# A change to a kernel

A Trainium2 kernel in raw Bass. Each change is traced through the code before it is run; then its result is given, and at the end why.

## The inputs

The reference program's inputs, by name, type and shape:

~~~text
x: float32 [4, 512, 256]
ctx_1024: float32 [4, 64, 256]
L0_xattn_Wv: float32 [256, 256]
L0_xattn_Wk: float32 [256, 256]
L0_xattn_Wq: float32 [256, 256]
L0_xattn_Wo: float32 [256, 256]
L0_xattn_bo: float32 [256]
L0_ffn_router_w: float32 [256, 8]
L0_ffn_router_b: float32 [8]
L0_ffn_w1: float32 [8, 256, 512]
L0_ffn_b1: float32 [8, 512]
L0_ffn_w2: float32 [8, 512, 256]
L0_ffn_b2: float32 [8, 256]
L0_ffn_sw1: float32 [2, 256, 512]
L0_ffn_sb1: float32 [2, 512]
L0_ffn_sw2: float32 [2, 512, 256]
L0_ffn_sb2: float32 [2, 256]
~~~

## The kernel

This version passes the check below. Parts that the changes do not touch are left out, as marked.

~~~python
import numpy as np
import concourse.bass as bass
from concourse import mybir
from contextlib import ExitStack
F32 = mybir.dt.float32
F32R = mybir.dt.float32r
BF16 = mybir.dt.bfloat16
I32 = mybir.dt.int32
U32 = mybir.dt.uint32
ALU = mybir.AluOpType
ACT = mybir.ActivationFunctionType
AX = mybir.AxisListType
P = 128
B, S, D = 4, 512, 256
TOK = B * S
NT = TOK // P
TPB = S // P
L = 64
NH, HD = 16, 16
C = D // P
HPC = P // HD
NJ = NH // 2
# ... lines 23 to 28 stand in the diff
XG_ROWS = FILL_ROW + P
TILES = (2 * TOK + NE * (P - 1)) // P
SKIP = 2 * TOK + 4096
def attention(nc, ios, keep, scratch):
    (x, ctx, Wv, Wk, Wq, Wo, bo, rw, rb, sb2) = ios
    p12, counts, metas = keep
    x1_d, xt_d, xg_d = scratch
    with ExitStack() as es:
        def sb(name, shape, dt=F32):
            return es.enter_context(nc.sbuf_tensor(name, shape, dt))
        def sem(name):
            return es.enter_context(nc.semaphore(name))
        xres = sb("xres", [P, NT, D])
        wraw = sb("wraw", [P, 4, C, D])
        craw = sb("craw", [P, C, D])
        WT = sb("WT", [P, 4, C, D])
        ctxT = sb("ctxT", [P, C, B * L])
        ctxT2 = sb("ctxT2", [P, C, B, 2, L])
        KT = sb("KT", [P, C, B, L])
        Vsb = sb("Vsb", [P, B, D])
        Kbd = sb("Kbd", [P, 2, C, HPC, L])
        Vbd = sb("Vbd", [P, 2, NJ, P])
        maskK = sb("maskK", [P, HPC])
        maskV = sb("maskV", [P, 4, HPC])
        ident = sb("ident", [P, P])
        tri = sb("tri", [P, P], BF16)
        ones = sb("ones", [P, P], BF16)
        bo_bc = sb("bo_bc", [P, D])
        rb_bc = sb("rb_bc", [P, NE])
        sb2_bc = sb("sb2_bc", [P, NSH, D])
        sbh = sb("sbh", [P, D])
        rws = sb("rws", [P, C, NE])
        iota8 = sb("iota8", [P, NE])
        ebase = sb("ebase", [P, NE])
        ids = sb("ids", [P, 2, NT], I32)
        half = sb("half", [P, 1])
# ... lines 65 to 68 left out
        st2 = sb("st2", [P, NT, 6])
        mv2 = sb("mv2", [P, NT, 2])
        ve2 = sb("ve2", [P, NT])
# ... lines 72 to 74 left out
        QT = sb("QT", [P, 2, C, P])
# ... lines 76 to 79 left out
        PT = sb("PT", [P, 2, NJ, P])
        OT = sb("OT", [P, 2, C, P])
        x1 = sb("x1", [P, 2, D])
        x1s = sb("x1s", [P, 2, D])
        rows = sb("rows", [P, 2, 2, TPB, ROW])
        x2T = sb("x2T", [P, 2, C, P])
        gates = sb("gates", [P, TPB, NE])
# ... lines 87 to 90 left out
        ohs = sb("ohs", [P, NT, NE], BF16)
        ohc = sb("ohc", [P, TPB + 1, NE], BF16)
        gd = sb("gd", [P, TPB])
        ge = sb("ge", [P, TPB])
# ... lines 95 to 100 left out
        psS = es.enter_context(nc.psum_tensor("psS", [P, 2, C, 512], F32))
        psP = es.enter_context(nc.psum_tensor("psP", [P, NJ, P], F32))
        psA = es.enter_context(nc.psum_tensor("psA", [P, 512], F32))
        psD = es.enter_context(nc.psum_tensor("psD", [P, 512], F32))
        psW = psS[:, :, :, :].rearrange("p a c n -> p (a c) n")
        ld_w, ld_c, ld_small = sem("ld_w"), sem("ld_c"), sem("ld_small")
        ld_x = [sem(f"ld_x{b}") for b in range(B)]
# ... lines 108 to 111 left out
        kbd_ready, vbd_ready = sem("kbd_ready"), sem("vbd_ready")
        st1_done, mv1_done, ve1_done, rs1_done, xn_done = sem("st1_done"), sem("mv1_done"), sem("ve1_done"), sem("rs1_done"), sem("xn_done")
        xnt_psum, xnt_sb, qt_psum, qt_sb = sem("xnt_psum"), sem("xnt_sb"), sem("qt_psum"), sem("qt_sb")
        scores_done, max_done, shift_done, exp_done = sem("scores_done"), sem("max_done"), sem("shift_done"), sem("exp_done")
        sum_done, inv_done, probs_done = sem("sum_done"), sem("inv_done"), sem("probs_done")
        pt_psum, pt_sb, ot_psum, ot_sb = sem("pt_psum"), sem("pt_sb"), sem("ot_psum"), sem("ot_sb")
        att_psum, x1_done, x1s_done, x1_stored = sem("att_psum"), sem("x1_done"), sem("x1s_done"), [sem(f"x1_stored{i}") for i in range(2)]
        xbo_done, sbh_done, small_done = sem("xbo_done"), sem("sbh_done"), sem("small_done")
        st2_done, mv2_done, ve2_done, rs2_done, rows_done = sem("st2_done"), sem("mv2_done"), sem("ve2_done"), sem("rs2_done"), sem("rows_done")
        x2t_psum, x2t_sb, x2t_stored = sem("x2t_psum"), sem("x2t_sb"), [sem(f"x2t_stored{i}") for i in range(2)]
        gates_psum, gates_done = sem("gates_psum"), sem("gates_done")
        ids_done = sem("ids_done")
        route, gap_ready, exp2_done, ohs_ready, ranks_psum = sem("route"), sem("gap_ready"), sem("exp2_done"), sem("ohs_ready"), sem("ranks_psum")
        ranks_read, slots_ready, scattered, total_psum = sem("ranks_read"), sem("slots_ready"), [sem(f"scattered{i}") for i in range(2)], sem("total_psum")
        block = es.enter_context(nc.Block())
        @block.sync
        def _(sp):
            for m, w in enumerate((Wq, Wk, Wv, Wo)):
                sp.dma_start(wraw[:, m], w.rearrange("(c p) e -> p c e", p=P)).then_inc(ld_w, 16)
            for b in range(B):
                sp.dma_start(xres[:, b * TPB:(b + 1) * TPB], x[b].rearrange("(t p) d -> p t d", p=P)).then_inc(ld_x[b], 16)
            for g in range(NT):
                sp.wait_ge(x1s_done, g + 1)
                sp.dma_start(x1_d[g], x1s[:, g % 2]).then_inc(x1_stored[g % 2], 16)
                sp.wait_ge(x2t_sb, g + 1)
                sp.dma_start(xt_d[:, :, g * P:(g + 1) * P], x2T[:, g % 2]).then_inc(x2t_stored[g % 2], 16)
# ... lines 138 to 141 left out
        def _(pool):
# ... lines 143 to 145 left out
            pool.memset(tri[:], 1.0).then_inc(consts, 1)
            pool.memset(ones[:], 1.0).then_inc(consts, 1)
# ... lines 148 to 153 left out
            pool.affine_select(out=tri[:], in_=tri[:], compare_op=ALU.is_ge, fill=0.0, base=-1,
                               pattern=[[1, P]], channel_multiplier=-1).then_inc(consts, 1)
            pool.affine_select(out=maskK[:], in_=maskK[:], compare_op=ALU.is_ge, fill=0.0, base=0,
                               pattern=[[-HD, HPC]], channel_multiplier=1).then_inc(consts, 1)
            pool.affine_select(out=maskV[:], in_=maskV[:], compare_op=ALU.is_ge, fill=0.0, base=0,
                               pattern=[[2 * L, 4], [-L, HPC]], channel_multiplier=1).then_inc(consts, 1)
            pool.iota(iota8[:], pattern=[[1, NE]], base=0, channel_multiplier=0,
                      allow_small_or_imprecise_dtypes=True).then_inc(consts, 1)
            pool.iota(ebase[:], pattern=[[CAP, NE]], base=0, channel_multiplier=0,
                      allow_small_or_imprecise_dtypes=True).then_inc(consts, 1)
            pool.iota(ids[:, 0, :], pattern=[[P, NT]], base=0, channel_multiplier=1).then_inc(consts, 1)
            pool.iota(ids[:, 1, :], pattern=[[P, NT]], base=TOK, channel_multiplier=1).then_inc(consts, 1)
            pool.iota(filler[:, D:D + 1].bitcast(I32), pattern=[[0, 1]], base=SKIP, channel_multiplier=1).then_inc(consts, 1)
            pool.wait_ge(consts, 17)
            pool.affine_select(out=maskK[:], in_=maskK[:], compare_op=ALU.is_ge, fill=0.0, base=HD - 1,
                               pattern=[[HD, HPC]], channel_multiplier=-1).then_inc(consts, 1)
            pool.affine_select(out=maskV[:], in_=maskV[:], compare_op=ALU.is_ge, fill=0.0, base=L - 1,
                               pattern=[[-2 * L, 4], [L, HPC]], channel_multiplier=-1).then_inc(consts, 1)
            pool.dma_start(xg_d[FILL_ROW:FILL_ROW + P, :], filler[:]).then_inc(fillers, 16)
            pool.wait_ge(ld_small, 16 * 4)
            pool.tensor_tensor(out=sbh[:], in0=sb2_bc[:, 0], in1=sb2_bc[:, 1], op=ALU.add).then_inc(small_done, 1)
            pool.wait_ge(small_done, 1)
            pool.tensor_scalar(out=sbh[:], in0=sbh[:], scalar1=1.0 / NSH, scalar2=None, op0=ALU.mult).then_inc(small_done, 1)
            pool.wait_ge(small_done, 2)
            def k_diagonal(b):
                if b == 0:
                    pool.wait_ge(kv_sb, C)
                    pool.wait_ge(consts, 19)
                if b >= 2:
                    pool.wait_ge(scores_done, TPB * (b - 1))
                for c in range(C):
                    pool.tensor_tensor(out=Kbd[:, b % 2, c], in0=KT[:, c, b].unsqueeze(1).to_broadcast([P, HPC, L]),
                                       in1=maskK[:].unsqueeze(2).to_broadcast([P, HPC, L]), op=ALU.mult).then_inc(kbd_ready, 1)
            k_diagonal(0)
            def rstd1(g):
                pool.wait_ge(ve1_done, g + 1)
# ... lines 190 to 202 stand in the diff
                    g = s - 1
# ... lines 204 to 216 stand in the diff
                    pool.wait_ge(ids_done, b + 1)
                    pool.wait_ge(slots_ready, b + 1)
                    for t in range(TPB):
                        for k in range(2):
                            pool.indirect_dma_start(xg_d, bass.IndirectOffsetOnAxis(ap=slots[:, b % 2, k, t:t + 1], axis=0),
                                                    rows[:, b % 2, k, t, :], None).then_inc(scattered[b % 2], 16)
            for parity in range(2):
                pool.wait_ge(scattered[parity], 16 * NT)
            pool.wait_ge(fillers, 16)
        @block.scalar
        def _(act):
            nc.scalar.dma_start(craw[:], ctx.rearrange("(r b) k e -> (b k) r e", b=2)).then_inc(ld_c, 16)
            nc.scalar.dma_start(bo_bc[:], bo.partition_broadcast(P)).then_inc(ld_small, 16)
            nc.scalar.dma_start(rb_bc[:], rb.partition_broadcast(P)).then_inc(ld_small, 16)
            nc.scalar.dma_start(sb2_bc[:], sb2.partition_broadcast(P)).then_inc(ld_small, 16)
            nc.scalar.dma_start(rws[:], rw.rearrange("(c p) e -> p c e", p=P)).then_inc(ld_small, 16)
            for m in range(4):
                act.wait_ge(wt_psum, m + 1)
                nc.scalar.activation(WT[:, m], psW[:, m].rearrange("p (c f) -> p c f", c=C), ACT.Copy).then_inc(wt_sb, 1)
            act.wait_ge(ctxt_psum, 1)
            nc.scalar.activation(ctxT[:], psA[:, :].rearrange("p (c n) -> p c n", c=C), ACT.Copy).then_inc(ctxt_sb, 1)
            for c in range(C):
                nc.scalar.activation(ctxT2[:, c], psA[:, c * 256:(c + 1) * 256].rearrange("p (b k) -> p b k", b=B).unsqueeze(2).to_broadcast([P, B, 2, L]),
                                     ACT.Copy).then_inc(ctxt_sb, 1)
            act.wait_ge(kv_psum, 1)
            nc.scalar.activation(KT[:, 0], psP[:, 0:2].rearrange("p a (b k) -> p (a b) k", k=L), ACT.Copy, scale=float(HD) ** -0.5).then_inc(kv_sb, 1)
            nc.scalar.activation(KT[:, 1], psP[:, 4:6].rearrange("p a (b k) -> p (a b) k", k=L), ACT.Copy, scale=float(HD) ** -0.5).then_inc(kv_sb, 1)
            act.wait_ge(kv_psum, 2)
            nc.scalar.activation(Vsb[:], psW[:, :, 0:D], ACT.Copy).then_inc(kv_sb, 1)
            def xnt_evac(g):
                act.wait_ge(xnt_psum, g + 1)
                if g >= 2:
                    act.wait_ge(qt_psum, g - 1)
                nc.scalar.activation(xnT[:, g % 2], psA[:, 0:D].rearrange("p (c n) -> p c n", c=C), ACT.Copy).then_inc(xnt_sb, 1)
            def qt_evac(g):
                act.wait_ge(qt_psum, g + 1)
                if g >= 2:
                    act.wait_ge(scores_done, g - 1)
# ... lines 255 to 289 stand in the diff
            def stats(g):
                b = g // TPB
                if g % TPB == 0:
                    dve.wait_ge(ld_x[b], 16)
                nc.vector.bn_stats(st1[:, g], xres[:, g]).then_inc(st1_done, 1)
            def norm1(g):
                dve.wait_ge(rs1_done, g + 1)
                if g >= 2:
                    dve.wait_ge(xnt_psum, g - 1)
                nc.vector.tensor_scalar(out=xn[:, g % 2], in0=xres[:, g], scalar1=mv1[:, g, 0:1], scalar2=rs1[:, g:g + 1],
                                        op0=ALU.subtract, op1=ALU.mult).then_inc(xn_done, 1)
            def aggregate(g):
                dve.wait_ge(st1_done, g + 1)
# ... lines 303 to 309 stand in the diff
            norm1(0)
            norm1(1)
            def v_diagonal(b):
                if b == 0:
                    dve.wait_ge(kv_sb, C + 1)
                    dve.wait_ge(consts, 19)
                if b >= 2:
                    dve.wait_ge(ot_psum, TPB * (b - 1))
                for c in range(C):
                    nc.vector.tensor_tensor(out=Vbd[:, b % 2, 4 * c:4 * c + 4].rearrange("p j (h d) -> p j h d", d=HD),
                                            in0=Vsb[:, b, c * P:(c + 1) * P].rearrange("p (h d) -> p h d", d=HD).unsqueeze(1).to_broadcast([P, 4, HPC, HD]),
                                            in1=maskV[:].unsqueeze(3).to_broadcast([P, 4, HPC, HD]), op=ALU.mult).then_inc(vbd_ready, 1)
            v_diagonal(0)
            routed = [0]
            def chain(ins):
                routed[0] += 1
                ins.then_inc(route, 1)
                dve.wait_ge(route, routed[0])
            chain(nc.vector.memset(ohc[:, 0], 0.0))
            def choose(b):
                dve.wait_ge(gates_done, TPB * (b + 1))
                for t in range(TPB):
                    ins = nc.vector.max(out=top[:, t], in_=gates[:, t])
                chain(ins)
                for t in range(TPB):
                    ins = nc.vector.max_index(out=topi[:, t], in_max=top[:, t], in_values=gates[:, t])
                chain(ins)
                nc.vector.tensor_tensor(out=gd[:], in0=top[:, :, 1], in1=top[:, :, 0], op=ALU.subtract).then_inc(gap_ready, 1)
                chain(nc.vector.tensor_copy(topf[:].rearrange("p k t -> p t k"), topi[:, :, 0:2]))
                for k in range(2):
                    ins = nc.vector.tensor_tensor(out=oh[:, k], in0=iota8[:].unsqueeze(1).to_broadcast([P, TPB, NE]),
                                                  in1=topf[:, k].unsqueeze(2).to_broadcast([P, TPB, NE]), op=ALU.is_equal)
                chain(ins)
                chain(nc.vector.tensor_tensor(out=ohs[:, b * TPB:(b + 1) * TPB], in0=oh[:, 0], in1=oh[:, 1], op=ALU.add))
                for t in range(TPB):
                    ins = nc.vector.tensor_tensor(out=ohc[:, t + 1], in0=ohc[:, t], in1=ohs[:, b * TPB + t], op=ALU.add)
                    if t < TPB - 1:
                        chain(ins)
                ins.then_inc(ohs_ready, 1)
            def place(b):
                dve.wait_ge(ranks_psum, b + 1)
                nc.vector.tensor_tensor(out=rk[:], in0=psD[:, 384:384 + TPB * NE].rearrange("p (t e) -> p t e", e=NE),
                                        in1=ebase[:].unsqueeze(1).to_broadcast([P, TPB, NE]), op=ALU.add).then_inc(ranks_read, 1)
                dve.wait_ge(ranks_read, b + 1)
                for k in range(2):
                    ins = nc.vector.tensor_tensor(out=pk[:, k], in0=oh[:, k], in1=rk[:], op=ALU.mult)
                chain(ins)
                chain(nc.vector.reduce_sum(slotf[:], pk[:], axis=AX.X))
                if b >= 2:
                    dve.wait_ge(scattered[b % 2], 16 * 2 * TPB * (b // 2))
                nc.vector.tensor_copy(slots[:, b % 2], slotf[:]).then_inc(slots_ready, 1)
                dve.wait_ge(exp2_done, b + 1)
                chain(nc.vector.tensor_scalar(out=ge1[:], in0=ge[:], scalar1=1.0, scalar2=None, op0=ALU.add))
                chain(nc.vector.reciprocal(p12[:, 0, b * TPB:(b + 1) * TPB], ge1[:]))
# ... lines 364 to 386 stand in the diff
                        dve.wait_ge(x1s_done, g - 1)
                    nc.vector.tensor_tensor(out=x1[:, g % 2], in0=psD[:, 0:D], in1=xres[:, g], op=ALU.add).then_inc(x1_done, 1)
                if s < NT:
                    if s >= 3:
                        dve.wait_ge(pt_psum, s - 2)
# ... lines 392 to 407 stand in the diff
                        dve.wait_ge(scattered[b % 2], 16 * 2 * TPB * (b // 2))
# ... lines 409 to 431 stand in the diff
        def _(pe):
            pe.wait_ge(consts, 17)
            pe.wait_ge(ld_w, 16 * 4)
            for m in range(4):
                for c in range(C):
                    for f in range(C):
                        last = nc.tensor.transpose(psW[:, m, c * D + f * P:c * D + (f + 1) * P], wraw[:, m, f, c * P:(c + 1) * P], ident[:])
                last.then_inc(wt_psum, 1)
            pe.wait_ge(ld_c, 16)
            for c in range(C):
                for r in range(C):
                    last = nc.tensor.transpose(psA[:, c * 256 + r * P:c * 256 + (r + 1) * P], craw[:, r, c * P:(c + 1) * P], ident[:])
            last.then_inc(ctxt_psum, 1)
            pe.wait_ge(ctxt_sb, 1 + C)
            pe.wait_ge(wt_sb, 4)
            for f in range(C):
                for c in range(C):
                    last = nc.tensor.matmul(psP[:, 4 * f:4 * f + 2].rearrange("p a n -> p (a n)"), WT[:, 1, c, f * P:(f + 1) * P], ctxT[:, c],
                                            start=(c == 0), stop=(c == C - 1))
            last.then_inc(kv_psum, 1)
            for b in range(B):
                for c in range(C):
                    last = nc.tensor.matmul(psW[:, b, 0:D], ctxT2[:, c, b].rearrange("p a k -> p (a k)"), WT[:, 2, c],
                                            start=(c == 0), stop=(c == C - 1))
            last.then_inc(kv_psum, 1)
            def xn_transpose(g):
                pe.wait_ge(xn_done, g + 1)
                for c in range(C):
                    last = nc.tensor.transpose(psA[:, c * P:(c + 1) * P], xn[:, g % 2, c * P:(c + 1) * P], ident[:])
                last.then_inc(xnt_psum, 1)
            def queries(g):
                pe.wait_ge(xnt_sb, g + 1)
                for f in range(C):
                    for c in range(C):
                        last = nc.tensor.matmul(psA[:, D + f * P:D + (f + 1) * P], WT[:, 0, c, f * P:(f + 1) * P], xnT[:, g % 2, c],
                                                start=(c == 0), stop=(c == C - 1))
                last.then_inc(qt_psum, 1)
# ... lines 469 to 491 stand in the diff
                    if s % TPB == 0:
                        pe.wait_ge(kbd_ready, C * (b + 1))
                    pe.wait_ge(qt_sb, s + 1)
                    if s >= 2:
                        pe.wait_ge(shift_done, s - 1)
                    for c in range(C):
                        last = nc.tensor.matmul(psS[:, s % 2, c], QT[:, s % 2, c], Kbd[:, b % 2, c].rearrange("p h k -> p (h k)"),
                                                start=True, stop=True)
# ... lines 500 to 505 stand in the diff
                    if g >= 1:
                        pe.wait_ge(pt_sb, g)
# ... lines 508 to 553 stand in the diff
HALF = 256
NQ = TOK // HALF
def shared_experts(nc, ios, keep, scratch):
    (w1, w2, sw1, sb1, sw2) = ios
    w_hi, w_lo, counts, row_tab, exp_tab, tabs_ready = keep
    x1_d, xt_d, xg_d, acc_d = scratch
    with ExitStack() as es:
        def sb(name, shape, dt=F32):
            return es.enter_context(nc.sbuf_tensor(name, shape, dt))
        def sem(name):
            return es.enter_context(nc.semaphore(name))
        s_hi = sb("s_hi", [P, NSH, WPE], F32R)
        s_lo = sb("s_lo", [P, NSH, WPE], F32R)
        raw = sb("raw", [P, 2, WPE // 2])
        xt = sb("xt", [P, 2, C, HALF])
        xt_hi = sb("xt_hi", [P, 2, C, HALF], F32R)
        xt_lo = sb("xt_lo", [P, 2, C, HALF], F32R)
        g = sb("g", [P, 2, HALF])
        h_hi = sb("h_hi", [P, NSH, HC, HALF], F32R)
        h_lo = sb("h_lo", [P, NSH, HC, HALF], F32R)
        x1 = sb("x1b", [P, 2, D])
        acc = sb("accs", [P, 2, D])
        sb1T = sb("sb1T", [P, NSH, HC])
        filler = sb("filler2", [P, ROW])
        tile_f = sb("tile_f", [1, TILES])
        ntf = sb("ntf", [1, NE])
        nti = sb("nti", [1, 2, NE], I32)
        cum = sb("cum", [1, NE])
        onef = sb("onef", [1, NE])
        past = sb("past", [1, 2, NE, TILES])
        exp_f = sb("exp_f", [1, TILES])
        row_f = sb("row_f", [1, 3, TILES])
        fill_f = sb("fill_f", [1, 2, NE])
        fill_i = sb("fill_i", [1, NE], I32)
        psH = es.enter_context(nc.psum_tensor("psH", [P, 4, 512], F32))
        psY = es.enter_context(nc.psum_tensor("psY", [P, 4, 512], F32))
# ... lines 590 to 653 left out
        def _(act):
            nc.scalar.dma_start(sb1T[:], sb1.rearrange("s (p c) -> p s c", p=P)).then_inc(b1_in, 16)
            done = [0]
            def split(n):
                act.wait_ge(raw_in[n % 2], 16 * (n // 2 + 1))
                nc.scalar.activation(piece_target(0, n), raw[:, n % 2], ACT.Copy).then_inc(hi_done, 1)
            def x1_load(q):
                for u in range(2):
# ... lines 662 to 664 left out
                    nc.scalar.dma_start(x1[:, u], x1_d[t]).then_inc(x1_in[u], 16)
# ... lines 666 to 668 left out
            for q in range(NQ):
# ... lines 670 to 673 left out
                nc.scalar.activation(xt_hi[:, q % 2], xt[:, q % 2], ACT.Copy).then_inc(xhi_done, 1)
# ... lines 675 to 693 left out
        def _(dve):
# ... lines 695 to 701 left out
            chain(V.tensor_scalar(out=nti[:, 0], in0=counts[0:1, :], scalar1=float(P - 1), scalar2=None, op0=ALU.add))
            chain(V.tensor_scalar(out=nti[:, 1], in0=nti[:, 0], scalar1=P.bit_length() - 1, scalar2=None, op0=ALU.arith_shift_right))
            chain(V.tensor_copy(ntf[:], nti[:, 1]))
            chain(V.tensor_tensor_scan(out=cum[:], data0=onef[:], data1=ntf[:], initial=0.0, op0=ALU.mult, op1=ALU.add))
# ... lines 706 to 708 left out
            V.tensor_tensor(out=fill_f[:, 1], in0=fill_f[:, 0], in1=counts[0:1, :], op=ALU.add)
# ... lines 710 to 715 left out
            chain(V.scalar_tensor_tensor(out=row_f[:, 0], in0=row_f[:, 1], scalar=float(P), in1=row_f[:, 2], op0=ALU.mult, op1=ALU.add))
            chain(V.tensor_scalar(out=row_f[:, 1], in0=row_f[:, 0], scalar1=-1.0, scalar2=float(FILL_ROW), op0=ALU.mult, op1=ALU.add))
            chain(V.tensor_tensor(out=row_f[:, 2], in0=row_f[:, 1], in1=past[:, 0, NE - 1], op=ALU.mult))
            chain(V.tensor_tensor(out=row_f[:, 1], in0=row_f[:, 0], in1=row_f[:, 2], op=ALU.add))
            V.tensor_copy(row_tab[:], row_f[:, 1]).then_inc(tabs_ready, 1)
            V.tensor_copy(exp_tab[:], exp_f[:]).then_inc(tabs_ready, 1)
            for q in range(NQ):
# ... lines 723 to 732 left out
                for u in range(2):
# ... lines 734 to 738 left out
                    V.scalar_tensor_tensor(out=acc[:, u], in0=psY[:, (q % 2) * 2 + u, 0:D], scalar=1.0 / NSH, in1=x1[:, u],
                                           op0=ALU.mult, op1=ALU.add).then_inc(acc_done, 1)
        @block.tensor
        def _(pe):
            for q in range(NQ):
                for s in range(NSH):
# ... lines 745 to 748 left out
                    for c in range(HC):
# ... lines 750 to 753 left out
                        for ch in range(C):
                            w = slice(ch * HF + c, (ch + 1) * HF, HC)
                            for a, b in ((s_lo, xt_hi), (s_hi, xt_lo), (s_hi, xt_hi)):
                                last = nc.tensor.matmul(psH[:, n % 4, 0:HALF], a[:, s, w], b[:, q % 2, ch], start=(k == 0), stop=(k == 3 * C - 1))
                                k += 1
                        last.then_inc(h_psum, 1)
                for s in range(NSH):
# ... lines 761 to 763 left out
                    for u in range(2):
                        for c in range(HC):
                            w = slice(C * HF + c * D, C * HF + (c + 1) * D)
                            for k, (a, b) in enumerate(((h_hi, s_lo), (h_lo, s_hi), (h_hi, s_hi))):
                                last = nc.tensor.matmul(psY[:, (q % 2) * 2 + u, 0:D], a[:, s, c, u * P:(u + 1) * P], b[:, s, w],
                                                        start=(s == 0 and c == 0 and k == 0), stop=(s == NSH - 1 and c == HC - 1 and k == 2))
                    last.then_inc(y_psum, 1)
def routed_experts(nc, ios, keep, scratch, out):
# ... lines 772 to 774 left out
    with ExitStack() as es:
        def sb(name, shape, dt=F32):
            return es.enter_context(nc.sbuf_tensor(name, shape, dt))
        def sem(name):
            return es.enter_context(nc.semaphore(name))
# ... lines 780 to 782 left out
        NXB, NYB = 8, 4
# ... lines 784 to 795 left out
        ps = es.enter_context(nc.psum_tensor("ps3", [P, 8, 512], F32))
# ... lines 797 to 833 left out
        def _(act):
            nc.scalar.dma_start(b1T[:], b1.rearrange("e (p c) -> p e c", p=P)).then_inc(small, 16)
            nc.scalar.dma_start(b2_bc[:], b2.partition_broadcast(P)).then_inc(small, 16)
            for t in range(-1, TILES + 1):
                if t + 1 < TILES:
# ... lines 839 to 842 left out
                    nc.scalar.activation(x_hi[:, n % 2], ps[:, n % 2, 0:D].rearrange("p (c n) -> p c n", c=C), ACT.Copy).then_inc(xhi_done, 1)
                if 0 <= t < TILES:
# ... lines 845 to 847 left out
                    nc.scalar.activation(hpre[:, t % 2], ps[:, 2 + t % 2], ACT.Copy).then_inc(hpre_done, 1)
# ... lines 849 to 863 left out
        def _(dve):
# ... lines 865 to 867 left out
            for t in range(-1, TILES + 2):
# ... lines 869 to 873 left out
                if 1 <= t <= TILES:
# ... lines 875 to 879 left out
                    V.tensor_tensor(out=hb[:, n % 2], in0=ps[:, 4 + n % 2].rearrange("p (c n) -> p c n", c=HC),
                                    in1=b1T[:, bass.ds(e, 1), :].squeeze(1).unsqueeze(2).to_broadcast([P, HC, P]), op=ALU.add).then_inc(hb_done, 1)
# ... lines 882 to 884 left out
                if 2 <= t:
# ... lines 886 to 890 left out
                    V.tensor_tensor(out=y[:, n % NYB], in0=ps[:, 6 + n % 2, 0:D], in1=b2_bc[:, bass.ds(e, 1), :].squeeze(1),
                                    op=ALU.add).then_inc(y_done, 1)
            for t in range(NT):
                dve.wait_ge(yin_in[t % 4], 32 * (t // 4 + 1))
                V.scalar_tensor_tensor(out=ain[:, t % 4], in0=yin[:, t % 4, 0], scalar=p12[:, 0, t:t + 1], in1=ain[:, t % 4],
                                       op0=ALU.mult, op1=ALU.add).then_inc(half_done, 1)
# ... lines 897 to 899 left out
                V.scalar_tensor_tensor(out=fin[:, t % 4], in0=yin[:, t % 4, 1], scalar=p12[:, 1, t:t + 1], in1=ain[:, t % 4],
                                       op0=ALU.mult, op1=ALU.add).then_inc(fin_done, 1)
        @block.tensor
        def _(pe):
            pe.wait_ge(cst, 2)
            pe.wait_ge(tabs_ready, 2)
            def x_transpose(n):
# ... lines 907 to 909 left out
                for c in range(C):
                    last = nc.tensor.transpose(ps[:, n % 2, c * P:(c + 1) * P], xg[:, n % NXB, c * P:(c + 1) * P], ident[:])
                last.then_inc(xt_psum, 1)
            x_transpose(0)
            for t in range(TILES + 2):
                if t + 1 < TILES:
                    x_transpose(t + 1)
                if t < TILES:
# ... lines 918 to 922 left out
                    for c in range(C):
                        for a, b in ((x_hi, w_lo), (x_lo, w_hi), (x_hi, w_hi)):
                            last = nc.tensor.matmul(ps[:, 2 + t % 2], a[:, t % 2, c], b[:, bass.ds(e, 1), c * HF:(c + 1) * HF].squeeze(1),
                                                    start=(k == 0), stop=(k == 3 * C - 1))
                            k += 1
                    last.then_inc(hid_psum, 1)
                if 1 <= t <= TILES:
# ... lines 930 to 933 left out
                    for c in range(HC):
                        last = nc.tensor.transpose(ps[:, 4 + n % 2, c * P:(c + 1) * P], hpre[:, n % 2, c:HF:HC], ident[:])
                    last.then_inc(ht_psum, 1)
                if 2 <= t:
# ... lines 938 to 943 left out
                    for c in range(HC):
                        for a, b in ((h_hi, w_lo), (h_lo, w_hi), (h_hi, w_hi)):
                            last = nc.tensor.matmul(ps[:, 6 + n % 2, 0:D], a[:, n % 2, c],
# ... lines 947 to 949 left out
                    last.then_inc(res_psum, 1)
def build(nc, a, out):
# ... lines 952 to 956 left out
    with ExitStack() as es:
        def sb(name, shape, dt=F32):
            return es.enter_context(nc.sbuf_tensor(name, shape, dt))
# ... lines 960 to 976 left out
def kernel(**inputs):
# ... lines 978 to 985 left out
    out = nc.dram_tensor("out", (B, S, D), F32, kind="ExternalOutput").ap()
# ... lines 987 to 989 left out
~~~

## The check

Each version is built for the chip and then run in the instruction-level simulator with its race detector on. The run must end, and the outputs must be finite and agree with the reference within bounds. A version can fail by a data race, a semaphore race, a deadlock, NaN or inf, wrong values, a read of memory that it has not written, or a refusal by the build. The simulator fills memory that was never written with NaN and refuses most reads of bytes that still belong to an earlier tile.

## Change 1, to the kernel above

~~~diff
--- before.py
+++ after.py
@@ -23,6 +23,7 @@
 NE, NSH, HF = 8, 2, 512
 HC = HF // P
 EPS = 1e-5
+LAST = 8
 ROW = D + 4
 CAP = TOK + P
 FILL_ROW = NE * CAP
@@ -190,13 +191,11 @@
                 pool.tensor_tensor(out=rs1[:, g:g + 1], in0=ve1[:, g:g + 1], in1=half[:], op=ALU.pow).then_inc(rs1_done, 1)
             for g in range(TPB):
                 rstd1(g)
-            for s in range(NT + 6):
-                if s % TPB == 1 and s // TPB + 1 < B:
-                    k_diagonal(s // TPB + 1)
+            for s in range(NT + LAST):
                 if s + TPB < NT:
                     rstd1(s + TPB)
-                if 4 <= s < NT + 4:
-                    g = s - 4
+                if 5 <= s < NT + 5:
+                    g = s - 5
                     pool.wait_ge(ve2_done, g + 1)
                     pool.tensor_tensor(out=rs2[:, g:g + 1], in0=ve2[:, g:g + 1], in1=half[:], op=ALU.pow).then_inc(rs2_done, 1)
                 if 1 <= s <= NT:
@@ -204,13 +203,15 @@
                     pool.wait_ge(inv_done, g + 1)
                     pool.tensor_tensor(out=Pr[:, g % 3], in0=Pr[:, g % 3], in1=inv[:, g % 2].unsqueeze(2).to_broadcast([P, NH, L]),
                                        op=ALU.mult).then_inc(probs_done, 1)
-                if 4 <= s < NT + 4:
-                    g = s - 4
+                if s % TPB == 1 and s // TPB + 1 < B:
+                    k_diagonal(s // TPB + 1)
+                if 5 <= s < NT + 5:
+                    g = s - 5
                     if g >= 2:
                         pool.wait_ge(x1_stored[g % 2], 16 * (g // 2))
                     pool.tensor_tensor(out=x1s[:, g % 2], in0=x1[:, g % 2], in1=sbh[:], op=ALU.add).then_inc(x1s_done, 1)
-                b = (s - 6) // TPB
-                if s >= 6 + 3 and (s - 6) % TPB == 3:
+                if s >= 7 + 3 and (s - 7) % TPB == 3:
+                    b = (s - 7) // TPB
                     if b >= 2:
                         pool.wait_ge(scattered[b % 2], 16 * 2 * TPB * (b // 2))
                     pool.tensor_copy(rows[:, b % 2, :, :, D].bitcast(I32), ids[:, :, b * TPB:(b + 1) * TPB]).then_inc(ids_done, 1)
@@ -255,35 +256,35 @@
                 nc.scalar.activation(QT[:, g % 2], psA[:, D:2 * D].rearrange("p (c n) -> p c n", c=C), ACT.Copy).then_inc(qt_sb, 1)
             xnt_evac(0)
             qt_evac(0)
-            for s in range(NT + 6):
+            for s in range(NT + LAST):
+                if s >= 7 + 3 and (s - 7) % TPB == 3:
+                    act.wait_ge(gap_ready, (s - 7) // TPB + 1)
+                    nc.scalar.activation(ge[:], gd[:], ACT.Exp).then_inc(exp2_done, 1)
                 if s + 1 < NT:
                     xnt_evac(s + 1)
                     qt_evac(s + 1)
                 if s < NT:
                     act.wait_ge(shift_done, s + 1)
                     nc.scalar.activation(Pr[:, s % 3], Pr[:, s % 3], ACT.Exp).then_inc(exp_done, 1)
+                if 3 <= s < NT + 3:
+                    g = s - 3
+                    act.wait_ge(ot_psum, g + 1)
+                    if g >= 2:
+                        act.wait_ge(att_psum, g - 1)
+                    nc.scalar.activation(OT[:, g % 2], psA[:, D:2 * D].rearrange("p (c n) -> p c n", c=C), ACT.Copy).then_inc(ot_sb, 1)
                 if 2 <= s < NT + 2:
                     g = s - 2
                     act.wait_ge(pt_psum, g + 1)
                     if g >= 2:
                         act.wait_ge(ot_psum, g - 1)
                     nc.scalar.activation(PT[:, g % 2], psP[:], ACT.Copy).then_inc(pt_sb, 1)
-                if 4 <= s < NT + 4:
-                    g = s - 4
+                if 5 <= s < NT + 5:
+                    g = s - 5
                     act.wait_ge(x2t_psum, g + 1)
                     if g >= 2:
                         act.wait_ge(gates_psum, g - 1)
                         act.wait_ge(x2t_stored[g % 2], 16 * (g // 2))
                     nc.scalar.activation(x2T[:, g % 2], psA[:, 0:D].rearrange("p (c n) -> p c n", c=C), ACT.Copy).then_inc(x2t_sb, 1)
-                if 2 <= s < NT + 2:
-                    g = s - 2
-                    act.wait_ge(ot_psum, g + 1)
-                    if g >= 2:
-                        act.wait_ge(att_psum, g - 1)
-                    nc.scalar.activation(OT[:, g % 2], psA[:, D:2 * D].rearrange("p (c n) -> p c n", c=C), ACT.Copy).then_inc(ot_sb, 1)
-                if s >= 5 + 3 and (s - 5) % TPB == 3:
-                    act.wait_ge(gap_ready, (s - 5) // TPB + 1)
-                    nc.scalar.activation(ge[:], gd[:], ACT.Exp).then_inc(exp2_done, 1)
         @block.vector
         def _(dve):
             dve.wait_ge(ld_small, 16 * 4)
@@ -303,7 +304,7 @@
                 nc.vector.bn_aggr(mv1[:, g], st1[:, g]).then_inc(mv1_done, 1)
                 dve.wait_ge(mv1_done, g + 1)
                 nc.vector.tensor_scalar(out=ve1[:, g:g + 1], in0=mv1[:, g, 1:2], scalar1=EPS, scalar2=None, op0=ALU.add).then_inc(ve1_done, 1)
-            for g in range(TPB):
+            for g in range(TPB + 1):
                 stats(g)
             for g in range(TPB):
                 aggregate(g)
@@ -364,23 +365,13 @@
                 chain(nc.vector.tensor_tensor(out=p12[:, 1, b * TPB:(b + 1) * TPB], in0=p12[:, 0, b * TPB:(b + 1) * TPB], in1=ge[:], op=ALU.mult))
                 if b + 1 < B:
                     chain(nc.vector.tensor_copy(ohc[:, 0], ohc[:, TPB]))
-            for s in range(NT + 7):
-                if s >= 6 + 3 and (s - 6) % TPB == 3:
-                    place((s - 6) // TPB)
-                if 5 <= s < NT + 5:
-                    g = s - 5
-                    dve.wait_ge(gates_psum, g + 1)
-                    nc.vector.tensor_tensor(out=gates[:, g % TPB], in0=psD[:, D:D + NE], in1=rb_bc[:], op=ALU.add).then_inc(gates_done, 1)
-                    if g % TPB == TPB - 1:
-                        choose(g // TPB)
-                if s + TPB < NT:
-                    stats(s + TPB)
+            for s in range(NT + LAST):
                 if s < NT:
                     dve.wait_ge(scores_done, s + 1)
                     v = psS[:, s % 2].rearrange("p c (h k) -> p (c h) k", k=L)
                     nc.vector.reduce_max(mx[:, s % 2], v, axis=AX.X).then_inc(max_done, 1)
-                if 3 <= s < NT + 3:
-                    g = s - 3
+                if 4 <= s < NT + 4:
+                    g = s - 4
                     dve.wait_ge(att_psum, g + 1)
                     dve.wait_ge(xbo_done, g + 1)
                     if g >= 2:
@@ -392,16 +383,10 @@
                     dve.wait_ge(max_done, s + 1)
                     nc.vector.tensor_tensor(out=Pr[:, s % 3], in0=v, in1=mx[:, s % 2].unsqueeze(2).to_broadcast([P, NH, L]),
                                             op=ALU.subtract).then_inc(shift_done, 1)
-                    nc.vector.tensor_tensor(out=xres[:, s], in0=xres[:, s], in1=bo_bc[:], op=ALU.add).then_inc(xbo_done, 1)
-                if 3 <= s < NT + 3:
-                    dve.wait_ge(x1_done, g + 1)
-                    nc.vector.bn_stats(st2[:, g], x1[:, g % 2]).then_inc(st2_done, 1)
-                if s + TPB < NT:
-                    aggregate(s + TPB)
                 if s + 2 < NT:
                     norm1(s + 2)
-                if 4 <= s < NT + 4:
-                    g = s - 4
+                if 5 <= s < NT + 5:
+                    g = s - 5
                     b, t = g // TPB, g % TPB
                     dve.wait_ge(rs2_done, g + 1)
                     if b >= 2 and t == 0:
@@ -409,23 +394,40 @@
                     for k in range(2):
                         nc.vector.tensor_scalar(out=rows[:, b % 2, k, t, 0:D], in0=x1[:, g % 2], scalar1=mv2[:, g, 0:1],
                                                 scalar2=rs2[:, g:g + 1], op0=ALU.subtract, op1=ALU.mult).then_inc(rows_done, 1)
+                if s < NT:
+                    nc.vector.tensor_tensor(out=xres[:, s], in0=xres[:, s], in1=bo_bc[:], op=ALU.add).then_inc(xbo_done, 1)
+                if 4 <= s < NT + 4:
+                    g = s - 4
+                    dve.wait_ge(x1_done, g + 1)
+                    nc.vector.bn_stats(st2[:, g], x1[:, g % 2]).then_inc(st2_done, 1)
+                if s + TPB < NT:
+                    aggregate(s + TPB)
                 if s % TPB == 1 and s // TPB + 1 < B:
                     v_diagonal(s // TPB + 1)
-                if 3 <= s < NT + 3:
-                    g = s - 3
-                    dve.wait_ge(st2_done, g + 1)
-                    nc.vector.bn_aggr(mv2[:, g], st2[:, g]).then_inc(mv2_done, 1)
                 if s < NT:
                     dve.wait_ge(exp_done, s + 1)
                     nc.vector.reduce_sum(sm[:, s % 2], Pr[:, s % 3], axis=AX.X).then_inc(sum_done, 1)
-                if 3 <= s < NT + 3:
-                    dve.wait_ge(mv2_done, g + 1)
-                    nc.vector.tensor_scalar(out=ve2[:, g:g + 1], in0=mv2[:, g, 1:2], scalar1=EPS, scalar2=None, op0=ALU.add).then_inc(ve2_done, 1)
+                if 4 <= s < NT + 4:
+                    dve.wait_ge(st2_done, g + 1)
+                    nc.vector.bn_aggr(mv2[:, g], st2[:, g]).then_inc(mv2_done, 1)
+                if s + TPB + 1 < NT:
+                    stats(s + TPB + 1)
                 if s < NT:
                     dve.wait_ge(sum_done, s + 1)
                     if s >= 2:
                         dve.wait_ge(probs_done, s - 1)
                     nc.vector.reciprocal(inv[:, s % 2], sm[:, s % 2]).then_inc(inv_done, 1)
+                if 4 <= s < NT + 4:
+                    dve.wait_ge(mv2_done, g + 1)
+                    nc.vector.tensor_scalar(out=ve2[:, g:g + 1], in0=mv2[:, g, 1:2], scalar1=EPS, scalar2=None, op0=ALU.add).then_inc(ve2_done, 1)
+                if s >= 7 + 3 and (s - 7) % TPB == 3:
+                    place((s - 7) // TPB)
+                if 6 <= s < NT + 6:
+                    n = s - 6
+                    dve.wait_ge(gates_psum, n + 1)
+                    nc.vector.tensor_tensor(out=gates[:, n % TPB], in0=psD[:, D:D + NE], in1=rb_bc[:], op=ALU.add).then_inc(gates_done, 1)
+                    if n % TPB == TPB - 1:
+                        choose(n // TPB)
             dve.wait_ge(total_psum, 1)
             nc.vector.tensor_copy(counts[:], psD[:, 0:NE]).then_inc(metas, 1)
         @block.tensor
@@ -469,23 +471,23 @@
             xn_transpose(0)
             queries(0)
             pe.wait_ge(kv_sb, C + 1)
-            for s in range(NT + 6):
-                if 3 <= s < NT + 3:
-                    g = s - 3
+            for s in range(NT + LAST):
+                if 4 <= s < NT + 4:
+                    g = s - 4
                     pe.wait_ge(ot_sb, g + 1)
-                    if s >= 5:
-                        pe.wait_ge(gates_done, s - 4)
-                    if s >= 6 + 3 and (s - 6) % TPB == 3:
-                        pe.wait_ge(ranks_read, (s - 6) // TPB + 1)
+                    if s >= 7:
+                        pe.wait_ge(gates_done, s - 6)
+                    if s >= 8 + 3 and (s - 8) % TPB == 3:
+                        pe.wait_ge(ranks_read, (s - 8) // TPB + 1)
                     for c in range(C):
                         last = nc.tensor.matmul(psD[:, 0:D], OT[:, g % 2, c], WT[:, 3, c], start=(c == 0), stop=(c == C - 1))
                     last.then_inc(att_psum, 1)
                 if s + 1 < NT:
+                    if s >= 6:
+                        pe.wait_ge(x2t_sb, s - 5)
+                    elif s >= 4:
+                        pe.wait_ge(ot_sb, s - 3)
                     pe.wait_ge(qt_sb, s + 1)
-                    if s >= 3:
-                        pe.wait_ge(ot_sb, s - 2)
-                    if s >= 5:
-                        pe.wait_ge(x2t_sb, s - 4)
                     xn_transpose(s + 1)
                 if s < NT:
                     b = s // TPB
@@ -500,6 +502,40 @@
                     last.then_inc(scores_done, 1)
                 if s + 1 < NT:
                     queries(s + 1)
+                if 6 <= s < NT + 6:
+                    g = s - 6
+                    pe.wait_ge(x2t_sb, g + 1)
+                    pe.wait_ge(x1_done, min(s - 3, NT))
+                    if s >= 7:
+                        pe.wait_ge(gates_done, s - 6)
+                    if s >= 8 + 3 and (s - 8) % TPB == 3:
+                        pe.wait_ge(ranks_read, (s - 8) // TPB + 1)
+                    for c in range(C):
+                        last = nc.tensor.matmul(psD[:, D:D + NE], x2T[:, g % 2, c], rws[:, c], start=(c == 0), stop=(c == C - 1))
+                    last.then_inc(gates_psum, 1)
+                if s >= 7 + 3 and (s - 7) % TPB == 3:
+                    b = (s - 7) // TPB
+                    pe.wait_ge(ohs_ready, b + 1)
+                    pe.wait_ge(gates_done, TPB * (b + 1))
+                    for t in range(TPB):
+                        o = psD[:, 384 + t * NE:384 + (t + 1) * NE]
+                        nc.tensor.matmul(o, tri[:], ohs[:, b * TPB + t], start=True, stop=False)
+                        last = nc.tensor.matmul(o, ones[:], ohc[:, t], start=False, stop=True)
+                    last.then_inc(ranks_psum, 1)
+                if 3 <= s < NT + 3:
+                    g = s - 3
+                    b = g // TPB
+                    if g % TPB == 0:
+                        pe.wait_ge(vbd_ready, C * (b + 1))
+                    pe.wait_ge(pt_sb, g + 1)
+                    pe.wait_ge(qt_sb, min(s + 2, NT))
+                    if s >= 6:
+                        pe.wait_ge(x2t_sb, s - 5)
+                    for c in range(C):
+                        for j in range(4):
+                            last = nc.tensor.matmul(psA[:, D + c * P:D + (c + 1) * P], Vbd[:, b % 2, 4 * c + j], PT[:, g % 2, 4 * c + j],
+                                                    start=(j == 0), stop=(j == 3))
+                    last.then_inc(ot_psum, 1)
                 if 2 <= s < NT + 2:
                     g = s - 2
                     pe.wait_ge(probs_done, g + 1)
@@ -508,46 +544,14 @@
                     for j in range(NJ):
                         last = nc.tensor.transpose(psP[:, j], Pr[:, g % 3, 2 * j:2 * j + 2].rearrange("p h k -> p (h k)"), ident[:])
                     last.then_inc(pt_psum, 1)
-                if 4 <= s < NT + 4:
-                    g = s - 4
+                if 5 <= s < NT + 5:
+                    g = s - 5
                     b, t = g // TPB, g % TPB
                     pe.wait_ge(rows_done, 2 * (g + 1))
-                    pe.wait_ge(qt_sb, min(s + 2, NT))
+                    pe.wait_ge(ot_sb, min(s - 2, NT))
                     for c in range(C):
                         last = nc.tensor.transpose(psA[:, c * P:(c + 1) * P], rows[:, b % 2, 0, t, c * P:(c + 1) * P], ident[:])
                     last.then_inc(x2t_psum, 1)
-                if 2 <= s < NT + 2:
-                    g = s - 2
-                    b = g // TPB
-                    if g % TPB == 0:
-                        pe.wait_ge(vbd_ready, C * (b + 1))
-                    pe.wait_ge(pt_sb, g + 1)
-                    pe.wait_ge(qt_sb, min(s + 2, NT))
-                    if s >= 4:
-                        pe.wait_ge(x2t_sb, s - 3)
-                    for c in range(C):
-                        for j in range(4):
-                            last = nc.tensor.matmul(psA[:, D + c * P:D + (c + 1) * P], Vbd[:, b % 2, 4 * c + j], PT[:, g % 2, 4 * c + j],
-                                                    start=(j == 0), stop=(j == 3))
-                    last.then_inc(ot_psum, 1)
-                if 4 <= s < NT + 4:
-                    g = s - 4
-                    pe.wait_ge(x2t_sb, g + 1)
-                    if s < NT + 3:
-                        pe.wait_ge(x1_done, s - 2)
-                    for c in range(C):
-                        last = nc.tensor.matmul(psD[:, D:D + NE], x2T[:, g % 2, c], rws[:, c], start=(c == 0), stop=(c == C - 1))
-                    last.then_inc(gates_psum, 1)
-                if s >= 5 + 3 and (s - 5) % TPB == 3:
-                    b = (s - 5) // TPB
-                    pe.wait_ge(ohs_ready, b + 1)
-                    if s < NT + 3:
-                        pe.wait_ge(x1_done, s - 2)
-                    for t in range(TPB):
-                        o = psD[:, 384 + t * NE:384 + (t + 1) * NE]
-                        nc.tensor.matmul(o, tri[:], ohs[:, b * TPB + t], start=True, stop=False)
-                        last = nc.tensor.matmul(o, ones[:], ohc[:, t], start=False, stop=True)
-                    last.then_inc(ranks_psum, 1)
             pe.wait_ge(slots_ready, B)
             nc.tensor.matmul(psD[:, 0:NE], ones[:], ohc[:, TPB], start=True, stop=True).then_inc(total_psum, 1)
 WPE = C * HF + HC * D
~~~

### Trace

1. Hunks in order.
 - Header: new constant `LAST = 8`.
 - Pool: loop to NT+LAST = 24 trips; `rs2` and `x1s` move from s-4 to s-5; `k_diagonal` goes after the Pr multiply; the ids copy moves to (s-7).
 - ACT: `ge` exp moves to the front at (s-7); OT evacuation becomes g=s-3, ahead of PT (s-2); x2T becomes s-5.
 - DVE prologue: `stats` for 5 groups instead of 4.
 - DVE loop: x1 at s-4; norm1, then rows at s-5, then the xres bias add, st2, `aggregate(s + TPB)`, `v_diagonal`, sums, mv2, `stats(s + TPB + 1)`, inv, ve2, place, gates/choose at s-6.
 - PE: att at s-4 (psD), xn_transpose waits, gates at s-6 and ranks at s-7 (psD), ot at s-3 (psA upper half), pt at s-2 (psP), x2t at s-5 (psA lower half).

2. `LAST`: NT = 16. The latest stage is gates at s-6, ending at s=21, and ranks/place at s=10,14,18,22. Trips 0..23 cover them. No new buffer appears and no shape changes, so space is untouched.

3. Stats prologue. Is st1 ready for `aggregate(s + TPB)`? The prologue issues stats 0..4 and step s issues stats(s+5). At s=0 aggregate(4) waits `st1_done` 5, already issued. At s=5 aggregate(9) waits 10; issued are 5 + 5 = 10. At s=11 aggregate(15) waits 16, and stats(15) came at s=10. The bias add changes xres[s] only, long after stats(s) and after norm1(s) at step s-2. This closes.

4. psD in the early trips. Can att(1) at PE s=5 write while DVE still reads att(0) for x1(0)? PE waits `ot_sb` 2. ACT raises it at its step 4, behind exp(4), which waits `shift_done` 5. DVE issues that shift after x1(0) in the same step. The Trainium skill's page on PSUM says VectorE and ScalarE queues are strict FIFO, and engine-attached increments fire on completion, so the read is ordered first. No conflict here.

5. psA in the early trips.
 - At s=4, xn_transpose(5) waits `ot_sb` 1, covering ot(0) of step 3. Queries(5) waits for the lower-half evacuation through `xnt_sb` 6.
 - ot(1) at s=4 waits `qt_sb` 6.
 - At s=5, x2t(0) waits `ot_sb` 3, covering ot(2) of the same step.
 - At s=6, xn_transpose(7) waits `x2t_sb` 1, covering x2t(0).
 Each writer of the bank waits for the preceding ACT read.

6. Pr and the softmax path. Shift(s) waits `pt_psum` s-2; pt(s-3) runs at PE step s-1. At s=4 this is pt_psum 2, raised at PE step 3. PT evacuation g=2 at ACT step 4 waits `ot_psum` 1, raised by ot(0) at PE step 3. ot(1) waits `pt_sb` 2 from ACT step 3. Steps 0 to 4 progress.

7. Pool and DVE around rows. The DVE order inside a step changed: previously aggregate(s+4) stood before the rows write; now rows comes first. Can Pool deliver `rs2_done` in time? Take s=5, the first rows trip, g=0.
 DVE: `dve.wait_ge(rs2_done, g + 1)` is a wait for 1.
 Pool, step 5: `if s + TPB < NT: rstd1(s + TPB)` runs first, with g=9: `pool.wait_ge(ve1_done, g + 1)` waits for 10. Only after it comes the `rs2` pow with g = s - 5 = 0 that raises `rs2_done` to 1.

8. Who raises `ve1_done` to 10? The only increment is in `aggregate`. The prologue gives 4 (g=0..3). DVE steps 0..4 call aggregate(4)..aggregate(8), giving 9. The tenth is aggregate(9) in DVE step 5, and that call stands below the rows block. So DVE waits for rs2(0), which sits behind rstd1(9) on Pool, which waits for aggregate(9), which sits behind the rows wait on DVE. The cycle is closed.

9. Could Pool do rs2(0) on an earlier trip? Its guard is `5 <= s < NT + 5`, so s=5 is the first. Could the other order have existed before? In the old text both stages ran at s=4: Pool did rstd1(8) and then rs2(0), and DVE did aggregate(8) before its `rs2_done` wait. The old order had no cycle; the reordering creates it.

10. Do DVE and Pool reach these points? DVE step 5 needs scores(5) with `shift_done` 4, att(1), `pt_psum` 3 from PE step 4, and norm1(7) with `rs1_done` 8 from Pool step 3. All are available. Pool step 4 waits `ve1_done` 9, given by aggregate(8) in DVE step 4, and `inv_done` 4 from DVE step 3. Both engines arrive and stop.

11. A second place: `v_diagonal(2)` at DVE s=5 waits `ot_psum` 4. ot(3) is now at PE s=6, behind gates(0), which waits `x1_done` min(3, 16) = 3. x1(2) is on DVE at s=6, behind v_diagonal(2). This is another cycle, independent of the first. DVE meets the rows wait earlier in the same step, so the first one holds it.

12. `k_diagonal(2)` at Pool s=5 waits `scores_done` 4, raised at PE step 3; its move after the Pr multiply is harmless. The later ids, ranks and place stages at s=10 onward are never reached.

13. Weighing: the early bank and buffer accesses traced are ordered. Two wait cycles depend only on program order and fixed counts, so no timing avoids them. The forecast is a hang at loop step 5: DVE on `rs2_done` 1 and Pool on `ve1_done` 10, with PE and ACT stalling behind them.

Verdict before the run: it deadlocks (chance of passing: 2 in 100).

### Result

The version deadlocked.

~~~text
DeadlockException: Deadlock detected!
simulate(): machine quiescent with 29 timeline(s) still parked — deadlock:
  core 0 I-1659: parked on SemWait { wait: SyncWait { sync_type: semaphore, id: 151, ant_name: Some("rows_done"), wait_mode: sem_ge_imm, wait_value: Some(2), wait_reg: None }, receive_overhead_ns: 12 }
  core 0 I-192: parked on SemWait { wait: SyncWait { sync_type: semaphore, id: 121, ant_name: Some("ve1_done"), wait_mode: sem_ge_imm, wait_value: Some(10), wait_reg: None }, receive_overhead_ns: 35 }
  core 0 I-502: parked on SemWait { wait: SyncWait { sync_type: semaphore, id: 152, ant_name: Some("x2t_psum"), wait_mode: sem_ge_imm, wait_value: Some(1), wait_reg: None }, receive_overhead_ns: 8 }
[cut]
~~~

## Why change 1 failed

Another version passed the same check. Against the failing version:

~~~diff
--- before.py
+++ after.py
@@ -192,12 +192,12 @@
             for g in range(TPB):
                 rstd1(g)
             for s in range(NT + LAST):
-                if s + TPB < NT:
-                    rstd1(s + TPB)
                 if 5 <= s < NT + 5:
                     g = s - 5
                     pool.wait_ge(ve2_done, g + 1)
                     pool.tensor_tensor(out=rs2[:, g:g + 1], in0=ve2[:, g:g + 1], in1=half[:], op=ALU.pow).then_inc(rs2_done, 1)
+                if 1 <= s and s + TPB - 1 < NT:
+                    rstd1(s + TPB - 1)
                 if 1 <= s <= NT:
                     g = s - 1
                     pool.wait_ge(inv_done, g + 1)
@@ -402,7 +402,7 @@
                     nc.vector.bn_stats(st2[:, g], x1[:, g % 2]).then_inc(st2_done, 1)
                 if s + TPB < NT:
                     aggregate(s + TPB)
-                if s % TPB == 1 and s // TPB + 1 < B:
+                if s % TPB == 3 and s // TPB + 1 < B:
                     v_diagonal(s // TPB + 1)
                 if s < NT:
                     dve.wait_ge(exp_done, s + 1)
~~~

At loop step 5, DVE and Pool wait on each other. The moved rows block on DVE executes `dve.wait_ge(rs2_done, g + 1)` with g=0, before `aggregate(s + TPB)`. On Pool, `rstd1(s + TPB)` comes before the `rs2` pow, so Pool waits for `ve1_done` 10. The prologue gives 4 increments and DVE steps 0 to 4 give 5, so the count stays at 9. The tenth is aggregate(9), behind the DVE wait.

The message shows the Pool wait (I-192, `ve1_done` 10). It also shows `rows_done` 2 (I-1659), which is PE's x2t(0), and `x2t_psum` 1 (I-502), which is ACT's x2T(0). DVE parked on `rs2_done` is likely, as the list is cut.

The old text ran aggregate(8) before the rows wait in step 4, which protected the same Pool order.

The first repair hunk puts the pow first and makes the step-5 call rstd1(8), needing only `ve1_done` 9. It cures the cycle. The second hunk removes another cycle: v_diagonal(2) would wait for `ot_psum` 4 at step 5, while ot(3) sits behind gates(0) and `x1_done` 3, which needs x1(2) from DVE step 6.

The deciding rule is in the code: fixed counts and program order. A chip would hang too (not run); the Trainium skill's page on debugging hangs names unsatisfiable semaphore waits as a cause.

The trace in hindsight. The forecast was right. Steps 7 and 8 decided it: `rs2_done` 1 sits behind `ve1_done` 10, and 4 + 5 = 9 increments exist. The printed waits on `ve1_done` 10, `rows_done` 2 and `x2t_psum` 1 confirm the stop at step 5 with PE and ACT held behind it. The second cycle in step 11 was never reached, so the result does not show it; the code does. The passing version does not have it: v_diagonal(2) now runs at step 7, after ot(3) of PE step 6 can proceed. No deciding step rested on left-out lines.

To carry over. When stages are reordered inside a software-pipelined loop with in-order engines, take the first trip of each moved stage and check that each wait's producer does not stand, on its own engine, behind a wait for something the waiting engine issues later. Repeat this for each moved or newly overtaken wait, since one reordering can close several cycles.
